# A change to a kernel

A Trainium2 kernel in raw Bass. Each change is traced through the code before it is run; then its result is given, and at the end why.

## The inputs

From the reference program:

~~~python
kernel_name = 'mk_prb_d2_jaxref_r4_68b412'
~~~

The reference program's inputs, by name, type and shape:

~~~text
L0_attn_x: float32 [2, 1024, 512]
L0_attn_W_q: float32 [512, 512]
L0_attn_W_k: float32 [512, 128]
L0_attn_W_v: float32 [512, 128]
L0_attn_W_o: float32 [512, 512]
L0_ffn_W1: float32 [2048, 512]
L0_ffn_W2: float32 [512, 2048]
L0_ffn_W3: float32 [2048, 512]
L1_attn_Wq: float32 [512, 2048]
L1_attn_Wk: float32 [512, 512]
L1_attn_Wv: float32 [512, 512]
L1_attn_Wo: float32 [2048, 512]
L1_attn_lam: float32 [16]
L1_ffn_Wr: float32 [512, 32]
L1_ffn_Wg: float32 [32, 512, 352]
L1_ffn_Wu: float32 [32, 512, 352]
L1_ffn_Wd: float32 [32, 352, 512]
L1_ffn_Wsg: float32 [512, 1408]
L1_ffn_Wsu: float32 [512, 1408]
L1_ffn_Wsd: float32 [1408, 512]
L1_ffn_Wse: float32 [512, 1]
~~~

## The kernel

This version passes the check below. Parts that the changes do not touch are left out, as marked.

~~~python
from contextlib import ExitStack
import numpy as np
import concourse.bass as bass
from concourse import mybir
F32 = mybir.dt.float32
F32R = mybir.dt.float32r
U32 = mybir.dt.uint32
ALU = mybir.AluOpType
ACT = mybir.ActivationFunctionType
AX = mybir.AxisListType
P = 128
BATCH, SEQ, D = 2, 1024, 512
T = BATCH * SEQ
NT = T // P
KD = D // P
CH = 512
NC = T // CH
EPS = 1e-5
# ... lines 19 to 21 left out
QB = SEQ // P
# ... lines 23 to 29 left out
E, TOPK, CAP, F1, FS = 32, 4, 64, 352, 1408
SLOTS = E * CAP
# ... lines 32 to 34 left out
CREDIT = 64
OOB = 1 << 20
SIGNALS = {
# ... lines 38 to 49 left out
def shape_constants():
# ... lines 51 to 67 left out
    before = (q < k).astype(np.float32)
    misc = np.concatenate([np.eye(P), h, band, before, np.ones((P, P))], axis=1)
    expert = np.tile(np.arange(E, dtype=np.float32), (P, NT, 1)).reshape(P, NT * E)
# ... lines 71 to 75 left out
def build(nc, ins, out):
    consts = {k: nc.inline_tensor(v, name="c_" + k) for k, v in shape_constants().items()}
    consts = {k: (v if isinstance(v, bass.AP) else v.ap()) for k, v in consts.items()}
# ... lines 79 to 82 left out
    v_dram = nc.dram_tensor("v_dram", [T, 2 * P], F32).ap()
    w2_dram = nc.dram_tensor("w2_dram", [P, F0 // P, D], F32).ap()
    with ExitStack() as top:
        used = {}
        def sb(ctx, name, shape, dt=F32):
            used[name] = used.get(name, 0) + 1
            return ctx.enter_context(nc.sbuf_tensor(name if used[name] == 1 else f"{name}_{used[name]}", shape, dt))
        def sem(name):
            return top.enter_context(nc.semaphore(name))
        bank = top.enter_context(nc.psum_tensor("bank", [P, 8, 512], F32))
        X = sb(top, "X", [P, NT, D])
# ... lines 94 to 105 stand in the diff
            env["xh"], env["xl"] = sb(moe, "xn_hi", [P, KD, T], F32R), sb(moe, "xn_lo", [P, KD, T], F32R)
            r = dict(slot=sb(moe, "slot", [P, NT, TOPK], U32), wk=sb(moe, "wk", [P, NT, TOPK]),
                     gshared=sb(moe, "gshared", [P, NT]))
            with ExitStack() as heads:
                r.update(v=sb(heads, "v1", [P, NT, 2 * P]), w=sb(heads, "w1", [P, KD, 2 * P]), row=sb(heads, "row", [P, D]))
                with ExitStack() as rows:
                    r["xn"] = sb(rows, "xn_rows", [P, NT, D])
# ... lines 113 to 234 stand in the diff
    nc, sb = env["nc"], env["sb"]
    with ExitStack() as ctx:
        t = dict(v=sb(ctx, "v0", [P, BATCH * QB, KV0, HD0]), wo=sb(ctx, "wo0", [P, KD, D]),
                 probs=sb(ctx, "probs", [P, 4, HPT, CH]))
        t["w2"] = t["probs"][:, :, :, :].rearrange("p c j (i n) -> p c (j i) n", n=CW)
        with ExitStack() as c2:
            project0(env, c2, t)
        heads0(env, t)
def project0(env, ctx, t):
    nc, xnT, bank, ident, sb, ins, S = (env[k] for k in ("nc", "xnT", "bank", "ident", "sb", "ins", "p0"))
# ... lines 245 to 254 left out
    with nc.Block() as block:
        @block.sync
        def _(sp):
            for c0, c1, name in ((0, D, "W_q"), (D, D + P, "W_k"), (D + P, D + 2 * P, "W_v")):
                sp.dma_start(w[:, :, c0:c1], ins["L0_attn_" + name].rearrange("(k p) n -> p k n", p=P)).then_inc(S["w"], 16)
            sp.dma_start(rope[:, :, :], env["consts"]["rope0"].rearrange("p (a s) -> p a s", a=2)).then_inc(S["w"], 16)
            sp.dma_start(t["wo"][:, :, :], ins["L0_attn_W_o"].rearrange("(k p) n -> p k n", p=P)).then_inc(S["wo"], 16)
            for c in range(D // CW):
                sp.dma_start(t["w2"][:, c, :, :], ins["L0_ffn_W2"].rearrange(
                    "(h p) d -> p h d", p=P)[:, :, c * CW:(c + 1) * CW]).then_inc(env["fw"]["given"], 16)
            for c in range(NC):
                wait(sp, S["hi"], (c + 1) * NR)
                sp.dma_start(env["qk"][0, :, :, c * CH:(c + 1) * CH], hi[:, c % 2, :, :].bitcast(F32)).then_inc(S[f"staged{c % 2}"], 16)
                wait(sp, S["lo"], (c + 1) * NR)
                sp.dma_start(env["qk"][1, :, :, c * CH:(c + 1) * CH], lo[:, c % 2, :, :].bitcast(F32)).then_inc(S[f"staged{c % 2}"], 16)
            for half in range(2):
                wait(sp, S[f"staged{half}"], 16 * NC)
            wait(sp, S["wo"], 16)
            wait(sp, env["fw"]["given"], 16 * (D // CW))
        @block.tensor
        def _(pe):
            wait(pe, S["w"], 64)
            for c in range(NC):
                for f in range(NF):
                    wait(pe, S["read"], c * NF + f - (1 if f < NF - 4 else 3))
                    for k in range(KD):
                        mm = pe.matmul(bank[:, f % 4, :], w[:, k, f * P:(f + 1) * P],
                                       xnT[:, k, c * CH:(c + 1) * CH], start=(k == 0), stop=(k == KD - 1))
                    mm.then_inc(S["proj"], 1)
                wait(pe, S["read"], c * NF + NF)
                wait(pe, S["v_taken"], c)
                for s in range(CH // P):
                    mm = pe.transpose(bank[:, 6, s * P:(s + 1) * P], vT[:, s * P:(s + 1) * P], ident)
                mm.then_inc(S["v_rows"], 1)
        @block.vector
        def _(dve):
            wait(dve, S["w"], 64)
            for c in range(NC):
                at = slice(c % 2 * CH, c % 2 * CH + CH)
# ... lines 294 to 313 left out
        def _(act):
            for c in range(NC):
                if c > 1:
                    wait(act, S[f"staged{c % 2}"], 32 * (c // 2))
                for f in range(NR):
                    wait(act, S["rotated"], c * NR + f + 1)
                    act.activation(hi[:, c % 2, f, :], rot[:, f % 2, :], ACT.Copy).then_inc(S["hi"], 1)
                wait(act, S["v_rows"], c + 1)
                act.activation(t["v"][:, c * (CH // P):(c + 1) * (CH // P), :, :],
                               bank[:, 6, :].rearrange("p (s j d) -> p s j d", j=KV0, d=HD0),
                               ACT.Copy).then_inc(S["v_taken"], 1)
        @block.gpsimd
        def _(pool):
            for c in range(NC):
                for f in range(NR):
                    wait(pool, S["hi"], c * NR + f + 1)
                    pool.tensor_tensor(lo[:, c % 2, f, :], rot[:, f % 2, :], hi[:, c % 2, f, :].bitcast(F32),
                                       ALU.subtract).then_inc(S["lo"], 1)
def heads0(env, t):
    nc, X, bank, ones, had, sb, S, F = (env[k] for k in ("nc", "X", "bank", "ones", "had", "sb", "h0", "fw"))
    scale = float(HD0) ** -0.5
    SUBS = CH // P
    R = 3 * HD0
# ... lines 337 to 341 left out
    with ExitStack() as ctx:
# ... lines 343 to 351 left out
        with nc.Block() as block:
            @block.sync
            def _(sp):
# ... lines 355 to 368 left out
                def part(j):
# ... lines 370 to 398 left out
            def _(pool):
# ... lines 400 to 408 left out
                def norm(V):
                    row = oT[:, V % (KD + 1), :]
# ... lines 411 to 413 left out
                def mix(n):
# ... lines 415 to 417 left out
                    src, dst = (buf.rearrange("p (g two h) n -> p g two h n", two=2, h=h)
# ... lines 419 to 424 left out
                    if h == 8:
                        at = slice(4 * (k % 2), 4 * (k % 2) + 4)
                        i0, i1, o = src[:, 0, 0, at, :], src[:, 0, 1, at, :], dst[:, 0, u, at, :]
                    else:
                        g = 8 // h
                        at = slice(g // 2 * (k % 2), g // 2 * (k % 2 + 1))
# ... lines 431 to 448 left out
            def _(pe):
# ... lines 450 to 475 left out
                def values(V, s):
                    b = V // (TURNS // BATCH)
                    wait(pe, S["exps"], 2 * (V * QB + s) + 2)
                    if s == 0:
                        wait(pe, S["o_taken"], V)
                    for j in range(HPT):
                        mm = pe.matmul(bank[HD0 * j:HD0 * (j + 1), 6, :], t["v"][:, b * QB + s, j, :],
                                       probs[:, s % BUFS, j, :], start=(s == 0), stop=(s == QB - 1),
                                       skip_group_check=True)
                    mm.then_inc(S["valued"], 1)
# ... lines 486 to 513 left out
                for V in range(TURNS):
                    cc = V // QT0
                    for s in range(QB):
                        U, q = HPT * V + LEAD + s // 2, s % 2 * 2
                        last = (V, s - 1) if s else (V - 1, QB - 1)
# ... lines 519 to 541 left out
            def _(dve):
# ... lines 543 to 561 left out
                def add(cc, q):
                    wait(dve, S["y"], cc * SUBS + q + 1)
                    row = X[:, cc * SUBS + q, :]
                    dve.tensor_tensor(row, row, bank[:, q % 2, :], ALU.add).then_inc(S["added"], 1)
# ... lines 566 to 590 left out
            def _(act):
# ... lines 592 to 599 left out
                def take_values(V):
                    wait(act, S["valued"], (V + 1) * QB)
                    if V > KD:
                        wait(act, S["y"], (V - KD - 1) // QT0 * SUBS + SUBS)
                    act.activation(oT[:, V % (KD + 1), :], bank[:, 6, :], ACT.Copy).then_inc(S["o_taken"], 1)
                def take_sums(V):
                    wait(act, S["weighed"], (V + 1) * QB // 2)
                    wait(act, S["normed"], V)
                    act.activation(den[:, :], bank[:, 7, :], ACT.Copy).then_inc(S["d_taken"], 1)
                for n in range(4 * (D // CW)):
                    wait(act, F["raw"], n + 1)
                    act.activation(t["w2"][:, n // 4, 4 * (n % 4):4 * (n % 4) + 4, :],
                                   bank[:, 2 + n % 4, :].rearrange("p (a n) -> p a n", n=CW),
                                   ACT.Copy).then_inc(F["flat"], 1)
                wait(act, F["kept"], 16 * (D // CW))
# ... lines 615 to 624 left out
def swiglu(env, tag, block, ctx, tiles, gate_up, wd, ready, ready_value, scale=None, gate=None,
           down=None, merge=None, split=None):
    nc, sb, X, bank, S = (env[k] for k in ("nc", "sb", "X", "bank", "f" + tag))
    xnT = env["xnT"]
    SUBS, G = CH // P, 2
    PER = 2 * G
    raw = sb(ctx, "up_raw" + tag, [P, 2, KD, G * P])
    lo = sb(ctx, "up_lo" + tag, [P, 2, 2, KD, G * P], F32R)
    hi = sb(ctx, "up_hi" + tag, [P, 2, 2, KD, G * P], F32R)
    dh = sb(ctx, "down_hi" + tag, [P, 2, G, D], F32R)
    dl = sb(ctx, "down_lo" + tag, [P, 2, G, D], F32R)
    if split is None:
        xh = sb(ctx, "x_hi" + tag, [P, 2, KD, CH], F32R)
        xl = sb(ctx, "x_lo" + tag, [P, 2, KD, CH], F32R)
    hid = sb(ctx, "hid" + tag, [P, 2, CH])
# ... lines 640 to 645 stand in the diff
            with engine.Fori(0, full) as i:
                emit(i, (G, G), False)
        else:
            for i in range(full):
                emit(i, (G, G), False)
        rest = tiles - full * PER
        emit(full, (min(G, rest), rest - min(G, rest)), True)
    def plan(i, sizes, last):
        first = 0
# ... lines 655 to 667 left out
    def _(sp):
        load(sp, 0, G)
        if down is not None:
            sp.dma_start(wd[:, :, :], down).then_inc(ready, 16)
        def emit(i, sizes, last):
            for a, size, first, nxt in plan(i, sizes, last):
                if nxt:
                    load(sp, *nxt[1:])
        turns(sp, emit)
        if merge is not None:
            merge.store(sp, lambda c: wait(sp, S["added"], merge.numbers * NC * SUBS - (NC - 1 - c) * SUBS))
    @block.tensor
    def _(pe):
        def emit(i, sizes, last):
            steps = [(a, size, first, c, h) for a, size, first, _ in plan(i, sizes, last)
                     for c in range(NC) for h in range(size)]
            def up(n):
                a, size, first, c, h = steps[n]
# ... lines 686 to 703 left out
            def down(n):
                a, size, first, c, h = steps[n]
# ... lines 706 to 731 left out
    def high(act, number, buffer, size):
        wait(act, S["raw"], number * 32 + 32)
        wait(act, S["y"], number * (G * NC) - G * NC)
        for m in range(2):
            act.activation(hi[:, buffer, m, :, 0:size * P], raw[:, m, :, 0:size * P],
                           ACT.Copy).then_inc(S["hi"], 1)
        if isinstance(number, int) and number == 0:
            act.wait_ge(ready, ready_value)
        act.activation(dh[:, buffer, 0:size, :], wd[:, ds(number * G, size), :], ACT.Copy).then_inc(S["hi"], 1)
    def low(pool, number, buffer, size):
        for m in range(2):
            wait(pool, S["hi"], number * 3 + m + 1)
            pool.tensor_tensor(lo[:, buffer, m, :, 0:size * P], raw[:, m, :, 0:size * P], hi[:, buffer, m, :, 0:size * P].bitcast(F32),
                               ALU.subtract).then_inc(S["split"], 1)
        wait(pool, S["hi"], number * 3 + 3)
        pool.tensor_tensor(dl[:, buffer, 0:size, :], wd[:, ds(number * G, size), :], dh[:, buffer, 0:size, :].bitcast(F32), ALU.subtract).then_inc(
            S["split"], 1)
    @block.scalar
    def _(act):
# ... lines 751 to 753 left out
        def emit(i, sizes, last):
            n = 0
            for a, size, first, nxt in plan(i, sizes, last):
                for c in range(NC):
                    for h in range(size):
                        at = i * (PER * NC) + n
                        wait(act, S["up"], at + 1)
                        wait(act, S["gated"], at - 1)
                        act.activation(sg[:, n % 2, :], bank[:, 2 * (n % 2), :], ACT.Sigmoid).then_inc(S["sig"], 1)
                        wait(act, S["hidden"], at + 1)
                        wait(act, S["y"], at - 1)
                        act.activation(hh[:, n % 2, :], hid[:, n % 2, :], ACT.Copy).then_inc(S["hid_hi"], 1)
# ... lines 766 to 772 left out
    def _(pool):
        low(pool, 0, 0, G)
        def emit(i, sizes, last):
            for a, size, first, nxt in plan(i, sizes, last):
                if merge is not None:
                    merge.gather(pool, i * 2 + a)
                if nxt:
                    low(pool, nxt[1], nxt[0], nxt[2])
        turns(pool, emit)
    @block.vector
    def _(dve):
# ... lines 784 to 786 left out
            merge.clear(dve)
        def emit(i, sizes, last):
            def add(a, c, done):
                if merge is not None:
                    merge.settled(dve)
                wait(dve, S["y"], i * (PER * NC) + done)
                for s in range(SUBS):
                    row = X[:, c * SUBS + s, :]
                    wait(dve, S["added"], (i * 2 + a) * (NC * SUBS) - NC * SUBS + c * SUBS + s + 1)
# ... lines 796 to 801 stand in the diff
                    for h in range(size):
                        at = i * (PER * NC) + n
                        wait(dve, S["sig"], at + 1)
                        wait(dve, S["hid_hi"], at - 1)
                        wait(dve, S["parts"], at - 1)
                        dve.tensor_tensor(hid[:, n % 2, :], bank[:, 2 * (n % 2), :], sg[:, n % 2, :],
                                          ALU.mult).then_inc(S["gated"], 1)
                        wait(dve, S["gated"], at + 1)
                        dve.tensor_tensor(hid[:, n % 2, :], bank[:, 2 * (n % 2) + 1, :], hid[:, n % 2, :],
                                          ALU.mult).then_inc(S["hidden"], 1)
                        wait(dve, S["hid_hi"], at + 1)
                        wait(dve, S["y"], at - 1)
                        dve.tensor_tensor(hl[:, n % 2, :], hid[:, n % 2, :], hh[:, n % 2, :].bitcast(F32),
                                          ALU.subtract).then_inc(S["parts"], 1)
# ... lines 816 to 821 left out
                        if merge is not None and h == size - 1:
                            group = (i * 2 + a) * NC + c
                            merge.add(dve, group, lambda: wait(dve, S["added"], group * SUBS))
                    pending = (a, c, n)
            add(*pending)
        turns(dve, emit)
def feed_forward0(env):
    nc, sb, ins = (env[k] for k in ("nc", "sb", "ins"))
    with ExitStack() as ctx:
        w2 = sb(ctx, "w2", [P, HT0, D])
        loaded = env["down_loaded"] = env["sem"]("down_loaded")
# ... lines 833 to 848 stand in the diff
        topi = sb(ctx, "topi", [P, NT, 8], U32)
        topf = sb(ctx, "topf", [P, NT, 8])
        hot = sb(ctx, "hot", [P, TOPK, NT, E])
        mask = sb(ctx, "mask", [P, NT, E])
        slotv = sb(ctx, "slotv", [P, NT, E])
        base = sb(ctx, "base", [P, NT, E])
        tmp = sb(ctx, "tmp", [P, NT, E])
        exps = sb(ctx, "exps", [P, NT, TOPK])
        sums = sb(ctx, "sums", [P, 2, NT])
        slotf = sb(ctx, "slotf", [P, NT, TOPK])
        ok = sb(ctx, "ok", [P, NT, TOPK])
# ... lines 860 to 931 stand in the diff
                    instruction.then_inc(chain, 1)
                    dve.wait_ge(chain, steps[0])
                dve.wait_ge(loaded, 16)
                dve.wait_ge(lg_s, 2)
                for n in range(NT):
                    ins_ = dve.max(top[:, n, :], log[:, n, 0:E])
                step(ins_)
                for n in range(NT):
                    ins_ = dve.max_index(topi[:, n, :], top[:, n, :], log[:, n, 0:E])
                step(ins_)
                step(dve.tensor_copy(topf[:, :, :], topi[:, :, :]))
                step(dve.tensor_tensor(slotf[:, :, :], top[:, :, 0:TOPK],
                                       top[:, :, 0:1].to_broadcast([P, NT, TOPK]), ALU.subtract))
                dve.sem_inc(ex, 1)
                for k in range(TOPK):
                    step(dve.tensor_tensor(hot[:, k], iota[:, :, :], topf[:, :, k:k + 1].to_broadcast([P, NT, E]),
                                           ALU.is_equal))
                step(dve.tensor_tensor(mask[:, :, :], hot[:, 0], hot[:, 1], ALU.add))
                step(dve.tensor_tensor(mask[:, :, :], mask[:, :, :], hot[:, 2], ALU.add))
                step(dve.tensor_tensor(mask[:, :, :], mask[:, :, :], hot[:, 3], ALU.add))
                dve.sem_inc(cnt, 1)
# ... lines 953 to 960 stand in the diff
                step(dve.scalar_tensor_tensor(out=slotv[:, :, :], in0=iota[:, :, :], scalar=float(CAP),
                                              in1=tmp[:, :, :], op0=ALU.mult, op1=ALU.add))
                dve.wait_ge(lg_s, 3)
                for k in range(TOPK):
                    step(dve.tensor_tensor(tmp[:, :, :], hot[:, k], slotv[:, :, :], ALU.mult))
                    step(dve.tensor_reduce(slotf[:, :, k], tmp[:, :, :], AX.X, ALU.add))
                step(dve.tensor_copy(r["slot"][:, :, :], slotf[:, :, :]))
                step(dve.tensor_scalar(ok[:, :, :], slotf[:, :, :], float(SLOTS), None, ALU.is_lt))
                step(dve.tensor_reduce(sums[:, 0, :], exps[:, :, :], AX.X, ALU.add))
# ... lines 970 to 973 left out
def attention1(env, r):
    nc, sb, ins = (env[k] for k in ("nc", "sb", "ins"))
# ... lines 976 to 989 left out
def project_keys_values(env, block, S, g, t):
    ins, xh, xl, bank, ident = (env[k] for k in ("ins", "xh", "xl", "bank", "ident"))
# ... lines 992 to 994 left out
    def _(sp):
        if g == 0:
            sp.dma_start(rope[:, :, :], env["consts"]["rope1"].rearrange("p (a s) -> p a s", a=2)).then_inc(S["lam"], 16)
            sp.dma_start(lam[:, :], ins["L1_attn_lam"].partition_broadcast(P)).then_inc(S["lam"], 16)
            for half in ("woraw", "wraw"):
                sp.wait_ge(S[half], CREDIT + 16 * NT // 2)
        else:
            sp.dma_start(v[:, :, :], env["v_dram"].rearrange("(n p) d -> p n d", p=P)).then_inc(S["kw"], 16)
            sp.wait_ge(S["kw"], CREDIT + 64)
    @block.tensor
    def _(pe):
        pe.wait_ge(S["klo"], CREDIT + g + 2)
        for c in range(NC):
            pe.wait_ge(S["qdone"], CREDIT + rounds + c - 1)
            for a in range(2):
                for k in range(KD):
                    for m, (l, r) in enumerate(PARTS):
                        mm = pe.matmul(bank[:, 2 * (c % 2) + a, :], (wl if l else wh)[:, 0, k, a * P:(a + 1) * P],
                                       (xl if r else xh)[:, k, c * CH:(c + 1) * CH], start=(k == 0 and m == 0),
                                       stop=(k == KD - 1 and m == 2))
            mm.then_inc(S["proj"], 1)
    @block.vector
    def _(dve):
        dve.wait_ge(S["khi"], CREDIT + g + 2)
        dve.tensor_tensor(wl[:, 0, :, :], w[:, :, :], wh[:, 0, :, :].bitcast(F32), ALU.subtract).then_inc(S["klo"], 1)
        if g == 0:
            dve.wait_ge(S["lam"], CREDIT + 32)
            dve.tensor_scalar(lam[:, :], lam[:, :], -1.0, None, ALU.mult).then_inc(S["lam"], 1)
        for c in range(NC):
            dve.wait_ge(S["proj"], CREDIT + rounds + c + 1)
            dve.wait_ge(S["qdone"], CREDIT + rounds + c)
            rotate(dve, S, bank[:, 2 * (c % 2), :], bank[:, 2 * (c % 2) + 1, :],
                   k_[:, 0, c * CH:(c + 1) * CH], k_[:, 1, c * CH:(c + 1) * CH],
                   rope[:, 0, (c % 2) * CH:(c % 2 + 1) * CH], rope[:, 1, (c % 2) * CH:(c % 2 + 1) * CH], tr,
                   (rounds + c) * 2, lambda n: n)
    @block.scalar
    def _(act):
        act.wait_ge(S["kw"], CREDIT + (48 if g else 32))
        act.activation(wh[:, 0, :, :], w[:, :, :], ACT.Copy).then_inc(S["khi"], 1)
def rotate(dve, S, first, second, out1, out2, cos, sin, tr, done, at, names=("cos", "qdone"), halves=(0, 1)):
    pa, pc = names
    for half in halves:
# ... lines 1037 to 1040 left out
        last = dve.tensor_tensor(o, tr[:, 2 * half, :], tr[:, 2 * half + 1, :], op)
        if half == 1:
            last.then_inc(S[pc], 1)
def attention1_heads(env, block, S, g, t, r):
    X, xh, xl, bank, ident, band, ins = (env[k] for k in ("X", "xh", "xl", "bank", "ident", "band", "ins"))
# ... lines 1046 to 1055 left out
    sent = env["sem"]("d_sent") if g == 0 else None
# ... lines 1057 to 1092 left out
    def _(pe):
# ... lines 1094 to 1106 left out
        def scores(p):
# ... lines 1108 to 1112 left out
            for a in range(2):
                for h in range(2):
                    rows = slice(SUB * h, SUB * (h + 1))
# ... lines 1116 to 1127 left out
        def weigh(p):
# ... lines 1129 to 1131 left out
            for h in range(2):
                for m in range(kn):
                    at = (2 * (p % 2) + h) * P
# ... lines 1135 to 1164 left out
    def _(dve):
# ... lines 1166 to 1171 left out
        def mask(p, h):
# ... lines 1173 to 1203 left out
        def add(p):
            n = p % NT
            dve.wait_ge(S["y"], CREDIT + one + p + 1)
            dve.tensor_tensor(X[:, n, :], X[:, n, :], bank[:, OUT, :], ALU.add).then_inc(S["added"], 1)
# ... lines 1208 to 1319 left out
def feed_forward1(env, r):
    nc, X, xh, xl, bank, ident, sb, sem, ins, S, R = (env[k] for k in ("nc", "X", "xh", "xl", "bank", "ident", "sb", "sem",
                                                                        "ins", "f1", "e"))
    HT, SUBS = FS // P, CH // P
# ... lines 1324 to 1332 left out
    with ExitStack() as ctx:
# ... lines 1334 to 1351 left out
        rows = wu[:, 0, :, :, :].rearrange("p j k f -> p (j k f)")[:, 0:2 * D]
        cy = [wg[:, 0, :, :, :].rearrange("p j k f -> p (j k f)")[:, 2 * D * m:2 * D * (m + 1)] for m in range(2)] + [rows]
        cy = [y.rearrange("p (i d) -> p i d", i=2) for y in cy]
        with nc.Block() as block:
# ... lines 1356 to 1538 left out
            def _(dve):
                def add(n):
# ... lines 1541 to 1620 left out
~~~

## The check

Each version is built for the chip and then run in the instruction-level simulator with its race detector on. The run must end, and the outputs must be finite and agree with the reference within bounds. A version can fail by a data race, a semaphore race, a deadlock, NaN or inf, wrong values, a read of memory that it has not written, or a refusal by the build. The simulator fills memory that was never written with NaN and refuses most reads of bytes that still belong to an earlier tile. The race detector takes semaphore waits and drains, with what follows from them, as order. Queue order serves between TensorE's matmuls and transposes, except in the row-tile case below; on another engine it does not order a compute instruction's write after an earlier compute instruction's read, whatever the distance. It also counts as data races, when nothing orders them, two engines on one PSUM bank and 32-partition quadrant, reads included; two matmuls from different row tiles of one tiling mode into one bank and quadrant; and two Pool instructions in which different Q7 cores both read or both write the same 16 partitions, the cores being counted from each operand's start partition. A wait on an engine's compute instruction covers its earlier compute instructions. Most reads of SBUF or PSUM bytes last written under another tensor's name are refused, padding included.

## Change 1, to the kernel above

~~~diff
--- before.py
+++ after.py
@@ -94,12 +94,13 @@
         misc = sb(top, "misc", [P, 6 * P])
         ident, had, band = misc[:, 0:P], misc[:, P:2 * P], misc[:, 2 * P:4 * P]
         before, ones = misc[:, 4 * P:5 * P], misc[:, 5 * P:6 * P]
-        env = dict(nc=nc, ins=ins, out=out, sb=sb, sem=sem, bank=bank, X=X, ident=ident, had=had,
+        moments1 = had[:, 0:2 * NT].rearrange("p (n a) -> p n a", a=2)
+        env = dict(nc=nc, ins=ins, out=out, sb=sb, sem=sem, bank=bank, X=X, moments1=moments1, ident=ident, had=had,
                    band=band, before=before, ones=ones, consts=consts, misc=misc, xe=xe_dram, ye=ye_dram, qk=qk_dram, w2=w2_dram, xn=xn_dram, v_dram=v_dram)
         env.update({kind: {n: sem(f"{kind}_{n}") for n in names.split()} for kind, names in SIGNALS.items()})
         with ExitStack() as layer0:
             env["xnT"] = sb(layer0, "xnT", [P, KD, T])
-            layer_norm(env, "0", first=True)
+            layer_norm0(env)
             attention0(env)
             feed_forward0(env)
         with ExitStack() as moe:
@@ -113,122 +114,77 @@
                     r.update(wr=sb(rows, "wr", [P, KD, E + 1]), wrh=sb(rows, "wr_hi", [P, KD, P], F32R),
                              wrl=sb(rows, "wr_lo", [P, KD, P], F32R), wv=sb(rows, "wv", [P, KD, 4 * P]),
                              wvh=sb(rows, "wv_hi", [P, KD, 4 * P], F32R), wvl=sb(rows, "wv_lo", [P, KD, 4 * P], F32R))
-                    layer_norm(env, "1", rows=r["xn"], r=r)
-                    route(env, r)
+                    normalise_and_route(env, r)
                 attention1(env, r)
             feed_forward1(env, r)
-def layer_norm(env, tag, first=False, rows=None, r=None):
-    nc, X, bank, ident = env["nc"], env["X"], env["bank"], env["ident"]
-    sem = env["sem"]
-    consts_loaded = sem("ln_consts" + tag) if first else None
-    x_loaded = [sem(f"ln_x{tag}_{c}") for c in range(4)] if first else []
-    if first:
-        env["ln"] = [sem("ln_" + n) for n in ("stats", "aggr", "var", "sd", "rstd", "xn", "xt", "taken")]
+def layer_norm0(env):
+    nc, X, bank, ident, sem = (env[k] for k in ("nc", "X", "bank", "ident", "sem"))
+    consts_loaded = sem("ln_consts0")
+    x_loaded = [sem(f"ln_x0_{c}") for c in range(4)]
+    env["ln"] = [sem("ln_" + n) for n in ("stats", "aggr", "var", "sd", "rstd", "xn", "xt", "taken")]
     stats_done, aggr_done, var_done, sd_done, rstd_done, xn_ready, xt_ready, xt_taken = env["ln"]
-    once, tiles = (0, 0) if first else (1, NT)
-    high_done = sem("ln_high" + tag) if rows is not None else None
     QL = len(x_loaded)
     with ExitStack() as ctx:
-        stats = env["sb"](ctx, "ln_stats" + tag, [P, NT, 6])
-        mv = env["sb"](ctx, "ln_mv" + tag, [P, NT, 2])
-        sd = env["sb"](ctx, "ln_sd" + tag, [P, 2, NT])
-        xn = rows if rows is not None else env["sb"](ctx, "ln_xn" + tag, [P, 2, D])
-        slots = NT if rows is not None else 2
-        if first:
-            zero, zero_set, zeroed = env["sb"](ctx, "zero", [P, D]), sem("d_z"), sem("d_zeroed")
+        stats = env["sb"](ctx, "ln_stats0", [P, NT, 6])
+        mv = env["sb"](ctx, "ln_mv0", [P, NT, 2])
+        sd = env["sb"](ctx, "ln_sd0", [P, 2, NT])
+        xn = env["sb"](ctx, "ln_xn0", [P, 2, D])
+        zero, zero_set, zeroed = env["sb"](ctx, "zero", [P, D]), sem("d_z"), sem("d_zeroed")
         block = ctx.enter_context(nc.Block())
-        if first:
-            @block.gpsimd
-            def _(pool):
-                for kind in SIGNALS:
-                    for s in env[kind].values():
-                        pool.sem_inc(s, CREDIT)
-                pool.memset(zero[:, :], 0.0).then_inc(zero_set, 1)
-                pool.wait_ge(zero_set, 1)
-                for m in range(SLOTS // P):
-                    pool.dma_start(env["xe"][m * P:(m + 1) * P, :], zero[:, :]).then_inc(zeroed, 16)
-                pool.wait_ge(zeroed, 16 * SLOTS // P)
-            @block.sync
-            def _(sp):
-                src = env["ins"]["L0_attn_x"].rearrange("b (n p) d -> p (b n) d", p=P)
-                sp.dma_start(env["misc"][:, :], env["consts"]["misc"]).then_inc(consts_loaded, 16)
-                for c in range(QL):
-                    n = NT // QL
-                    sp.dma_start(X[:, c * n:(c + 1) * n, :], src[:, c * n:(c + 1) * n, :]).then_inc(x_loaded[c], 16)
-        if rows is not None:
-            wr, wrh, wrl, wv, wvh, wvl = (r[k] for k in ("wr", "wrh", "wrl", "wv", "wvh", "wvl"))
-            H, ins = env["h1"], env["ins"]
-            router_in, router_high = r["router_in"], r["router_high"] = env["sem"]("r_in"), env["sem"]("r_high")
-            @block.sync
-            def _(sp):
-                sp.dma_start(wr[:, :, 0:E], ins["L1_ffn_Wr"].rearrange("(k p) n -> p k n", p=P)).then_inc(router_in, 16)
-                sp.dma_start(wr[:, :, E:], ins["L1_ffn_Wse"].rearrange("(k p) n -> p k n", p=P),
-                             allow_slow_non_contiguous=True).then_inc(router_in, 16)
-                sp.dma_start(wv[:, :, :], ins["L1_attn_Wv"].rearrange("(k p) n -> p k n", p=P)).then_inc(H["kw"], 16)
-            @block.gpsimd
-            def _(pool):
-                pool.memset(wrh[:, :, :].bitcast(F32), 0.0).then_inc(router_high, 1)
-                pool.memset(wrl[:, :, :].bitcast(F32), 0.0).then_inc(router_high, 1)
-                pool.wait_ge(router_high, 3)
-                pool.tensor_tensor(wrl[:, :, 0:E + 1], wr[:, :, :], wrh[:, :, 0:E + 1].bitcast(F32), ALU.subtract).then_inc(
-                    router_high, 1)
-                pool.wait_ge(H["khi"], CREDIT + 1)
-                pool.tensor_tensor(wvl[:, :, :], wv[:, :, :], wvh[:, :, :].bitcast(F32), ALU.subtract).then_inc(H["klo"], 1)
-        def low_part(dve, n):
-            dve.wait_ge(high_done, n + 1)
-            at = slice(n * P, (n + 1) * P)
-            dve.tensor_tensor(env["xl"][:, :, at], bank[:, n % 4, :].rearrange("p (k t) -> p k t", k=KD),
-                              env["xh"][:, :, at].bitcast(F32), ALU.subtract).then_inc(xt_taken, 1)
+        @block.gpsimd
+        def _(pool):
+            for kind in SIGNALS:
+                for s in env[kind].values():
+                    pool.sem_inc(s, CREDIT)
+            pool.memset(zero[:, :], 0.0).then_inc(zero_set, 1)
+            pool.wait_ge(zero_set, 1)
+            for m in range(SLOTS // P):
+                pool.dma_start(env["xe"][m * P:(m + 1) * P, :], zero[:, :]).then_inc(zeroed, 16)
+            pool.wait_ge(zeroed, 16 * SLOTS // P)
+        @block.sync
+        def _(sp):
+            src = env["ins"]["L0_attn_x"].rearrange("b (n p) d -> p (b n) d", p=P)
+            sp.dma_start(env["misc"][:, :], env["consts"]["misc"]).then_inc(consts_loaded, 16)
+            for c in range(QL):
+                n = NT // QL
+                sp.dma_start(X[:, c * n:(c + 1) * n, :], src[:, c * n:(c + 1) * n, :]).then_inc(x_loaded[c], 16)
         @block.vector
         def _(dve):
             for n in range(NT):
-                if first and n % (NT // QL) == 0:
+                if n % (NT // QL) == 0:
                     dve.wait_ge(x_loaded[n // (NT // QL)], 16)
                 dve.bn_stats(stats[:, n, :], X[:, n, :]).then_inc(stats_done, 1)
             for n in range(NT):
-                dve.wait_ge(stats_done, tiles + n + 1)
+                dve.wait_ge(stats_done, n + 1)
                 dve.bn_aggr(mv[:, n, :], stats[:, n, :]).then_inc(aggr_done, 1)
-            dve.wait_ge(aggr_done, tiles + NT)
+            dve.wait_ge(aggr_done, NT)
             dve.tensor_scalar(sd[:, 0, :], mv[:, :, 1], EPS, None, ALU.add).then_inc(var_done, 1)
-            dve.wait_ge(sd_done, once + 1)
+            dve.wait_ge(sd_done, 1)
             dve.reciprocal(sd[:, 0, :], sd[:, 1, :]).then_inc(rstd_done, 1)
-            dve.wait_ge(rstd_done, once + 1)
+            dve.wait_ge(rstd_done, 1)
             for n in range(NT):
-                if n >= slots:
-                    dve.wait_ge(xt_ready, tiles + n - slots + 1)
-                dve.tensor_scalar(xn[:, n % slots, :], X[:, n, :], mv[:, n, 0:1], sd[:, 0, n:n + 1],
+                if n >= 2:
+                    dve.wait_ge(xt_ready, n - 1)
+                dve.tensor_scalar(xn[:, n % 2, :], X[:, n, :], mv[:, n, 0:1], sd[:, 0, n:n + 1],
                                   ALU.subtract, ALU.mult).then_inc(xn_ready, 1)
-                if rows is not None and n >= 2:
-                    low_part(dve, n - 2)
-            if rows is not None:
-                low_part(dve, NT - 2)
-                low_part(dve, NT - 1)
         @block.tensor
         def _(pe):
-            if first:
-                pe.wait_ge(consts_loaded, 16)
+            pe.wait_ge(consts_loaded, 16)
             for n in range(NT):
-                pe.wait_ge(xn_ready, tiles + n + 1)
+                pe.wait_ge(xn_ready, n + 1)
                 if n >= 4:
-                    pe.wait_ge(xt_taken, tiles + n - 3)
+                    pe.wait_ge(xt_taken, n - 3)
                 for k in range(KD):
-                    mm = pe.transpose(bank[:, n % 4, k * P:(k + 1) * P], xn[:, n % slots, k * P:(k + 1) * P], ident)
+                    mm = pe.transpose(bank[:, n % 4, k * P:(k + 1) * P], xn[:, n % 2, k * P:(k + 1) * P], ident)
                 mm.then_inc(xt_ready, 1)
         @block.scalar
         def _(act):
-            act.wait_ge(var_done, once + 1)
+            act.wait_ge(var_done, 1)
             act.activation(sd[:, 1, :], sd[:, 0, :], ACT.Sqrt).then_inc(sd_done, 1)
-            if rows is not None:
-                act.wait_ge(router_in, 32)
-                act.wait_ge(router_high, 2)
-                act.activation(wrh[:, :, 0:E + 1], wr[:, :, :], ACT.Copy).then_inc(router_high, 1)
-                act.wait_ge(H["kw"], CREDIT + 16)
-                act.activation(wvh[:, :, :], wv[:, :, :], ACT.Copy).then_inc(H["khi"], 1)
             for n in range(NT):
-                act.wait_ge(xt_ready, tiles + n + 1)
-                to, done = (env["xnT"], xt_taken) if rows is None else (env["xh"], high_done)
-                act.activation(to[:, :, n * P:(n + 1) * P], bank[:, n % 4, :].rearrange("p (k t) -> p k t", k=KD),
-                               ACT.Copy).then_inc(done, 1)
+                act.wait_ge(xt_ready, n + 1)
+                act.activation(env["xnT"][:, :, n * P:(n + 1) * P], bank[:, n % 4, :].rearrange("p (k t) -> p k t", k=KD),
+                               ACT.Copy).then_inc(xt_taken, 1)
 def wait(engine, signal, count):
     engine.wait_ge(signal, count + CREDIT)
 def attention0(env):
@@ -640,6 +596,7 @@
     hh = sb(ctx, "hid_hi" + tag, [P, 2, CH], F32R)
     hl = sb(ctx, "hid_lo" + tag, [P, 2, CH], F32R)
     sg = sb(ctx, "sg" + tag, [P, 2, CH])
+    stats = sb(ctx, "ln_stats1", [P, SUBS, 6])
     def turns(engine, emit):
         full = (tiles - 1) // PER
         if merge is None:
@@ -796,6 +753,13 @@
                     factor = scale if gate is None else gate[:, c * SUBS + s:c * SUBS + s + 1]
                     dve.scalar_tensor_tensor(out=row, in0=bank[:, 4 + s, :], scalar=factor, in1=row,
                                              op0=ALU.mult, op1=ALU.add).then_inc(S["added"], 1)
+                if last and a == 1:
+                    for s in range(SUBS):
+                        wait(dve, S["added"], (i * 2 + a) * (NC * SUBS) + c * SUBS + s + 1)
+                        dve.bn_stats(stats[:, s, :], X[:, c * SUBS + s, :]).then_inc(env["ln"][0], 1)
+                    for s in range(SUBS):
+                        dve.wait_ge(env["ln"][0], NT + c * SUBS + s + 1)
+                        dve.bn_aggr(env["moments1"][:, c * SUBS + s, :], stats[:, s, :]).then_inc(env["ln"][1], 1)
             n, pending = 0, None
             for a, size, first, nxt in plan(i, sizes, last):
                 for c in range(NC):
@@ -833,16 +797,21 @@
         with nc.Block() as block:
             swiglu(env, "0", block, ctx, HT0, (ins["L0_ffn_W1"], ins["L0_ffn_W3"]), w2, loaded, 16,
                    scale=float(F0) ** -0.5, down=env["w2"])
-def route(env, r):
-    nc, xh, xl, bank, ident, sem, sb, ins = (env[k] for k in ("nc", "xh", "xl", "bank", "ident", "sem", "sb", "ins"))
+def normalise_and_route(env, r):
+    nc, X, xh, xl, bank, ident, sem, sb, ins = (env[k] for k in ("nc", "X", "xh", "xl", "bank", "ident", "sem", "sb", "ins"))
     W = E + 1
+    SUBS = CH // P
     H, kept = env["h1"], sem("r_kept")
-    wrh, wrl, wvh, wvl, v, v_away = (r[k] for k in ("wrh", "wrl", "wvh", "wvl", "v", "row"))
-    v_away = v_away[:, :].rearrange("p (a n) -> p a n", a=2)
+    xn, wr, wrh, wrl, wv, wvh, wvl, v = (r[k] for k in ("xn", "wr", "wrh", "wrl", "wv", "wvh", "wvl", "v"))
+    v_away = r["row"][:, :].rearrange("p (a n) -> p a n", a=2)
     loaded, lgT, lgT_s, lg, lg_s, cnt, chain, ex = (sem("r_" + n) for n in
                                                     ("loaded", "lgT", "lgTs", "lg", "lgs", "cnt", "chain", "exp"))
+    router_in, router_high, high_done = sem("r_in"), sem("r_high"), sem("ln_high")
+    stats_done, aggr_done, var_done, sd_done, rstd_done, xn_ready, xt_ready, xt_taken = env["ln"]
     with ExitStack() as ctx:
-        logT = r["wv"][0:W, :, :].rearrange("p k n -> p (k n)")
+        logT = wv[0:W, :, :].rearrange("p k n -> p (k n)")
+        mv = env["moments1"]
+        sd = sb(ctx, "ln_sd1", [P, 2, NT])
         log = sb(ctx, "log", [P, NT, W])
         iota = sb(ctx, "iota", [P, NT, E])
         top = sb(ctx, "top", [P, NT, 8])
@@ -860,72 +829,178 @@
         with nc.Block() as block:
             @block.sync
             def _(sp):
-                sp.dma_start(iota[:, :, :], env["consts"]["expert"].rearrange("p (n e) -> p n e", e=E)).then_inc(loaded, 16)
-                sp.dma_start(env["xn"].rearrange("(n p) d -> p n d", p=P), r["xn"][:, :, :]).then_inc(kept, 16)
-                sp.dma_start(r["w"][:, :, :], ins["L1_attn_Wk"].rearrange("(k p) n -> p k n", p=P)[:, :, 0:2 * P]).then_inc(
-                    H["kw"], 16)
-                for n in range(NT):
+                def keep_rows(c):
+                    at = slice(c * SUBS, (c + 1) * SUBS)
+                    sp.wait_ge(xn_ready, NT + SUBS * (c + 1))
+                    sp.dma_start(env["xn"].rearrange("(n p) d -> p n d", p=P)[:, at, :], xn[:, at, :]).then_inc(kept, 16)
+                def keep_values(n):
                     sp.wait_ge(H["vtaken"], CREDIT + n + 1)
                     sp.dma_start(env["v_dram"][n * P:(n + 1) * P, :], v_away[:, n % 2, :]).then_inc(
                         H["wraw" if n % 2 else "woraw"], 16)
+                sp.dma_start(wr[:, :, 0:E], ins["L1_ffn_Wr"].rearrange("(k p) n -> p k n", p=P)).then_inc(router_in, 16)
+                sp.dma_start(wr[:, :, E:], ins["L1_ffn_Wse"].rearrange("(k p) n -> p k n", p=P),
+                             allow_slow_non_contiguous=True).then_inc(router_in, 16)
+                sp.dma_start(wv[:, :, :], ins["L1_attn_Wv"].rearrange("(k p) n -> p k n", p=P)).then_inc(H["kw"], 16)
+                sp.dma_start(iota[:, :, :], env["consts"]["expert"].rearrange("p (n e) -> p n e", e=E)).then_inc(loaded, 16)
+                sp.dma_start(r["w"][:, :, :], ins["L1_attn_Wk"].rearrange("(k p) n -> p k n", p=P)[:, :, 0:2 * P]).then_inc(
+                    H["kw"], 16)
+                keep_rows(0)
+                keep_rows(1)
+                for n in range(NT):
+                    if n in (1, 3):
+                        keep_rows(2 + n // 2)
+                    keep_values(n)
                 sp.wait_ge(loaded, 16)
-                sp.wait_ge(kept, 16)
+                sp.wait_ge(kept, 16 * NC)
             @block.tensor
             def _(pe):
-                def values(n):
-                    pe.wait_ge(H["vtaken"], CREDIT + n - 3)
+                def turn_rows(n):
+                    pe.wait_ge(xn_ready, NT + n + 1)
+                    if n >= 3:
+                        pe.wait_ge(xt_taken, NT + n - 2)
                     for k in range(KD):
-                        for part, (x, w) in enumerate(((xh, wvh), (xh, wvl), (xl, wvh))):
-                            mm = pe.matmul(bank[:, n % 4, :], x[:, k, n * P:(n + 1) * P], w[:, k, :],
-                                           start=(k == 0 and part == 0), stop=(k == KD - 1 and part == 2))
-                    mm.then_inc(H["vrows"], 1)
-                pe.wait_ge(r["router_high"], 4)
-                for c in range(NC):
+                        mm = pe.transpose(bank[:, n % 3, k * P:(k + 1) * P], xn[:, n, k * P:(k + 1) * P], ident)
+                    mm.then_inc(xt_ready, 1)
+                def logits(c):
+                    if c == 0:
+                        pe.wait_ge(router_high, 4)
+                    pe.wait_ge(xt_taken, NT + SUBS * (c + 1))
+                    pe.wait_ge(lgT_s, c)
                     for k in range(KD):
                         for part, (w, x) in enumerate(((wrh, xh), (wrh, xl), (wrl, xh))):
-                            mm = pe.matmul(bank[:, c, :], w[:, k, :], x[:, k, c * CH:(c + 1) * CH],
+                            mm = pe.matmul(bank[:, 3, :], w[:, k, :], x[:, k, c * CH:(c + 1) * CH],
                                            start=(k == 0 and part == 0), stop=(k == KD - 1 and part == 2))
                     mm.then_inc(lgT, 1)
-                for c in range(NC):
+                def turn_logits(c):
                     pe.wait_ge(lgT_s, c + 1)
-                    for s in range(CH // P):
-                        n = c * (CH // P) + s
+                    for s in range(SUBS):
+                        n = c * SUBS + s
                         mm = pe.transpose(bank[:, 4 + c // 2, (n % 8) * W:(n % 8 + 1) * W],
                                           logT[:, n * P:(n + 1) * P], ident[0:W, 0:W])
                     mm.then_inc(lg, 1)
-                pe.wait_ge(H["klo"], CREDIT + 1)
-                for n in range(6):
+                def values(n):
+                    if n == 0:
+                        pe.wait_ge(H["klo"], CREDIT + 1)
+                    pe.wait_ge(H["vtaken"], CREDIT + n - 1)
+                    for k in range(KD):
+                        for part, (x, w) in enumerate(((xh, wvh), (xh, wvl), (xl, wvh))):
+                            mm = pe.matmul(bank[:, 6 + n % 2, :], x[:, k, n * P:(n + 1) * P], w[:, k, :],
+                                           start=(k == 0 and part == 0), stop=(k == KD - 1 and part == 2))
+                    mm.then_inc(H["vrows"], 1)
+                n = 0
+                for c in range(NC):
+                    for s in range(SUBS):
+                        turn_rows(c * SUBS + s)
+                    while n < (0, 1, 3, 5)[c]:
+                        values(n)
+                        n += 1
+                    logits(c)
+                    if c:
+                        turn_logits(c - 1)
+                while n < 6:
                     values(n)
+                    n += 1
+                turn_logits(NC - 1)
+                while n < 13:
+                    values(n)
+                    n += 1
                 pe.wait_ge(cnt, 1)
-                pe.matmul(bank[:, 6, :], env["before"], mask[:, :, :], start=True, stop=True).then_inc(lg, 1)
-                pe.matmul(bank[:, 7, :], env["ones"], mask[:, :, :], start=True, stop=True).then_inc(lg, 1)
-                for n in range(6, NT):
+                pe.wait_ge(lg_s, 2)
+                pe.matmul(bank[:, 4, :], env["before"], mask[:, :, :], start=True, stop=True).then_inc(lg, 1)
+                pe.matmul(bank[:, 5, :], env["ones"], mask[:, :, :], start=True, stop=True).then_inc(lg, 1)
+                while n < NT:
                     values(n)
+                    n += 1
+            @block.gpsimd
+            def _(pool):
+                pool.memset(wrh[:, :, :].bitcast(F32), 0.0).then_inc(router_high, 1)
+                pool.memset(wrl[:, :, :].bitcast(F32), 0.0).then_inc(router_high, 1)
+                pool.wait_ge(router_high, 3)
+                pool.tensor_tensor(wrl[:, :, 0:E + 1], wr[:, :, :], wrh[:, :, 0:E + 1].bitcast(F32), ALU.subtract).then_inc(
+                    router_high, 1)
+                pool.wait_ge(H["khi"], CREDIT + 1)
+                pool.tensor_tensor(wvl[:, :, :], wv[:, :, :], wvh[:, :, :].bitcast(F32), ALU.subtract).then_inc(H["klo"], 1)
             @block.scalar
             def _(act):
-                def take(n):
-                    act.wait_ge(H["vrows"], CREDIT + n + 1)
-                    act.wait_ge(H["wraw" if n % 2 else "woraw"], CREDIT + 16 * (n // 2))
-                    act.activation(v[:, n, :], bank[:, n % 4, 0:2 * P], ACT.Copy)
-                    act.activation(v_away[:, n % 2, :], bank[:, n % 4, 2 * P:4 * P], ACT.Copy).then_inc(H["vtaken"], 1)
-                for c in range(NC):
+                def root(c):
+                    at = slice(c * SUBS, (c + 1) * SUBS)
+                    act.wait_ge(var_done, 1 + c + 1)
+                    act.activation(sd[:, 1, at], sd[:, 0, at], ACT.Sqrt).then_inc(sd_done, 1)
+                def take_rows(n):
+                    act.wait_ge(xt_ready, NT + n + 1)
+                    act.activation(xh[:, :, n * P:(n + 1) * P], bank[:, n % 3, :].rearrange("p (k t) -> p k t", k=KD),
+                                   ACT.Copy).then_inc(high_done, 1)
+                def take_logits(c):
+                    if c == 0:
+                        act.wait_ge(H["klo"], CREDIT + 1)
                     act.wait_ge(lgT, c + 1)
-                    act.activation(logT[:, c * CH:(c + 1) * CH], bank[0:W, c, :], ACT.Copy).then_inc(lgT_s, 1)
-                for g in range(2):
+                    act.activation(logT[:, c * CH:(c + 1) * CH], bank[0:W, 3, :], ACT.Copy).then_inc(lgT_s, 1)
+                def take_turned(g):
                     act.wait_ge(lg, 2 * (g + 1))
                     act.activation(log[:, 8 * g:8 * g + 8, :],
                                    bank[:, 4 + g, 0:8 * W].rearrange("p (n e) -> p n e", e=W),
                                    ACT.Copy).then_inc(lg_s, 1)
-                for n in range(6):
-                    take(n)
+                def take_values(n):
+                    act.wait_ge(H["vrows"], CREDIT + n + 1)
+                    act.wait_ge(H["wraw" if n % 2 else "woraw"], CREDIT + 16 * (n // 2))
+                    act.activation(v[:, n, :], bank[:, 6 + n % 2, 0:2 * P], ACT.Copy)
+                    act.activation(v_away[:, n % 2, :], bank[:, 6 + n % 2, 2 * P:4 * P], ACT.Copy).then_inc(H["vtaken"], 1)
+                for c in range(NC):
+                    root(c)
+                act.wait_ge(router_in, 32)
+                act.wait_ge(router_high, 2)
+                act.activation(wrh[:, :, 0:E + 1], wr[:, :, :], ACT.Copy).then_inc(router_high, 1)
+                act.wait_ge(H["kw"], CREDIT + 16)
+                act.activation(wvh[:, :, :], wv[:, :, :], ACT.Copy).then_inc(H["khi"], 1)
+                for n in range(2 * SUBS):
+                    take_rows(n)
+                take_logits(0)
+                take_values(0)
+                for c in range(2, NC):
+                    for s in range(SUBS):
+                        take_rows(c * SUBS + s)
+                    take_values(2 * c - 3)
+                    take_values(2 * c - 2)
+                    take_logits(c - 1)
+                take_turned(0)
+                take_values(5)
+                take_logits(NC - 1)
+                take_turned(1)
+                for n in range(6, 13):
+                    take_values(n)
                 act.wait_ge(ex, 1)
                 act.activation(exps[:, :, :], slotf[:, :, :], ACT.Exp).then_inc(lg_s, 1)
                 act.wait_ge(lg_s, 3)
                 act.activation(r["gshared"][:, :], log[:, :, E], ACT.Sigmoid).then_inc(lg_s, 1)
-                for n in range(6, NT):
-                    take(n)
+                for n in range(13, NT):
+                    take_values(n)
             @block.vector
             def _(dve):
+                def moments(c):
+                    at = slice(c * SUBS, (c + 1) * SUBS)
+                    dve.wait_ge(aggr_done, NT + SUBS * (c + 1))
+                    dve.tensor_scalar(sd[:, 0, at], mv[:, at, 1], EPS, None, ALU.add).then_inc(var_done, 1)
+                def inverse(c):
+                    at = slice(c * SUBS, (c + 1) * SUBS)
+                    dve.wait_ge(sd_done, 1 + c + 1)
+                    dve.reciprocal(sd[:, 0, at], sd[:, 1, at]).then_inc(rstd_done, 1)
+                def low_part(n):
+                    dve.wait_ge(high_done, n + 1)
+                    at = slice(n * P, (n + 1) * P)
+                    dve.tensor_tensor(xl[:, :, at], bank[:, n % 3, :].rearrange("p (k t) -> p k t", k=KD),
+                                      xh[:, :, at].bitcast(F32), ALU.subtract).then_inc(xt_taken, 1)
+                for c in range(NC):
+                    moments(c)
+                for c in range(NC):
+                    inverse(c)
+                for n in range(NT):
+                    dve.wait_ge(rstd_done, 1 + n // SUBS + 1)
+                    dve.tensor_scalar(xn[:, n, :], X[:, n, :], mv[:, n, 0:1], sd[:, 0, n:n + 1],
+                                      ALU.subtract, ALU.mult).then_inc(xn_ready, 1)
+                    if n >= 2:
+                        low_part(n - 2)
+                low_part(NT - 2)
+                low_part(NT - 1)
                 steps = [0]
                 def step(instruction):
                     steps[0] += 1
@@ -953,8 +1028,8 @@
                 dve.wait_ge(lg, NC + 2)
                 step(dve.memset(base[:, 0, :], 0.0))
                 for n in range(1, NT):
-                    step(dve.tensor_tensor(base[:, n, :], bank[:, 7, (n - 1) * E:n * E], base[:, n - 1, :], ALU.add))
-                step(dve.tensor_tensor(base[:, :, :], bank[:, 6, :].rearrange("p (n e) -> p n e", e=E),
+                    step(dve.tensor_tensor(base[:, n, :], bank[:, 5, (n - 1) * E:n * E], base[:, n - 1, :], ALU.add))
+                step(dve.tensor_tensor(base[:, :, :], bank[:, 4, :].rearrange("p (n e) -> p n e", e=E),
                                        base[:, :, :], ALU.add))
                 step(dve.tensor_scalar(tmp[:, :, :], base[:, :, :], float(CAP), float(OOB), ALU.is_ge, ALU.mult))
                 step(dve.tensor_tensor(tmp[:, :, :], tmp[:, :, :], base[:, :, :], ALU.add))
~~~

### Trace

1. The diff, in order.
- `moments1` becomes a view of `had[:, 0:2 * NT]`, inside `misc`.
- `layer_norm` shrinks to `layer_norm0`, with counts from 0.
- The layer-1 norm and `route` merge into `normalise_and_route`, one block instead of two.
- `swiglu` gains `stats` [P, 4, 6], and `bn_stats`/`bn_aggr` after the last adds, on `ln[0]` and `ln[1]`.
- SP in the merged block issues the wr, wse, Wv, iota and Wk loads, then `keep_rows` and `keep_values`.
- PE uses banks 0-2 for row transposes, 3 for logits, 4/5 for turned logits and then counts, 6/7 for values.
- Pool, ACT and DVE take over the removed norm's work. The counting reads move to banks 5 and 4.

2. `moments1` overwrites 32 columns of the Hadamard matrix. Is `had` still needed? Among the printed lines it is unpacked in `heads0`, whose block ends before `feed_forward0`. `attention1_heads` and `feed_forward1` unpack other names. The bytes stay under the name `misc`, and the fp32 view is legal for VectorE. Nothing printed reads `had` later.

3. Is `last and a == 1` reached for all 16 rows? `w2` has 16 rows per column chunk, so `HT0` = 16, full = 3, and the last emit is i = 3 with sizes (2, 2). a = 1 covers c = 0..3, and the final `add(*pending)` stays inside that emit. For c = 0, s = 0 the wait is 7·16 + 0 + 1 = 113, the add just issued. For c = 3, s = 3 it is 128, the last add. `bn_stats` therefore reads finished rows.

4. `stats[:, s, :]` is reused from c to c + 1. Does `bn_stats` overwrite it while `bn_aggr` still reads? Before `bn_stats` at c = 1, s = 0, DVE waits for `added` 117. That increment comes from a DVE instruction issued after all four `bn_aggr` of c = 0, and a wait on an instruction covers earlier ones. `stats_done` runs 16 to 32 and `aggr_done` likewise, with waits `NT + ...`. The write after read is ordered.

5. Space during routing, per partition: X 32768, misc 3072, xn_hi and xn_lo 65536, slot/wk/gshared 576, v1/w1/row 22528, xn_rows 32768, wr and its halves 4624, wv and its halves 24576, together 186448. The inner tensors: sd 128, log 2112, iota 2048, three tops 1536, hot 8192, four of 2048, exps/sums/slotf/ok 896, together 23104. The total is 209552 bytes against about 208 KiB, so these fit.

6. `layer_norm0`: with n >= 2 the wait is `xt_ready` n − 1, so slot n % 2 is free. `xt_taken` n − 3 frees bank n % 4. It finishes with var, sd and rstd at 1, and xn, xt and taken at 16. Layer 1 waits at `1 + c + 1` and `NT + ...`, which agrees.

7. Row transposes: for n = 3 PE waits `xt_taken` 17, the low part of tile 0, which itself waited for `high_done` 1. ACT's and DVE's reads of bank 0 are thus both done before PE reuses it. At n = 15 the wait is 29, tile 12, the same bank.

8. Can the interleaving deadlock? PE: rows 0-3, logits(0), rows 4-7, values(0), logits(1). logits(1) needs `lgT_s` 1. ACT takes rows 0-7 and then logits(0), so it arrives. ACT's take_values(2) needs `woraw` 16 from keep_values(0), which follows keep_rows(1) at `xn_ready` 24; that is reachable. take_values(3) needs keep_values(1), behind keep_rows(2) at 28. DVE reaches tile 11 after low_part(8), and take_rows(8) precedes on ACT. keep_rows(3) at 32 needs low_part(12), after take_rows(12), which ACT issues before take_values(3). logits(3) needs `lgT_s` 3, and take_logits(2) follows take_values(4), which PE has issued. No cycle appears.

9. Banks 4 and 5: the count matmuls wait for `lg_s` 2, after both take_turned reads. Values wait `vtaken` n − 1, so bank 6 + n % 2 has been emptied of n − 2; the second ACT copy's increment covers the first. logT overlays `wv`: take_logits(0) waits for `klo` CREDIT + 1, so Pool's read of `wv` is over, and ACT's own earlier read follows from `khi`.

10. The removed block boundary also has waits to account for. SP now issues, with no wait between them: `sp.dma_start(wv[:, :, :], ...).then_inc(H["kw"], 16)`, the iota load on `loaded`, and `sp.dma_start(r["w"][:, :, :], ...).then_inc(H["kw"], 16)`. ACT has `act.wait_ge(H["kw"], CREDIT + 16)` and then reads `wv` into `wvh`. Does 16 identify the Wv load? Before, Wk was issued in `route`'s block, after the norm's block had ended with ACT past that wait. Now both DMAs are in flight while the count climbs from 64 to 96, and 80 can be made of increments from either.

11. Does queue order rescue it? Both go from SP. The Trainium skill's page on DMA states that completion is not FIFO per issuing engine, and warns that two DMAs in flight sharing one semaphore let a wait for the first pass early on the second's increments. No semaphore wait lies between the two `dma_start` lines; the first SP wait, `xn_ready` in keep_rows(0), comes after Wk. ACT's preceding waits on `router_in` 32 and `router_high` 2 say nothing about Wv. The wait at CREDIT + 16 can therefore be met by different increments, and the `wvh` copy may read `wv` before it lands.

12. The neighbours for comparison: `router_in` carries two loads but is waited at its full 32, and `kept` at 16·NC. For `woraw`/`wraw`, keep_values(n) follows `vtaken` n + 1, which follows ACT's wait for DMA n − 2, so only one is in flight each. Only `kw` is waited at a partial count.

13. The moments, pipeline order, banks and space hold. The one fault is the shared `kw` semaphore, present on every schedule because both DMAs are issued unconditionally. The forecast is a semaphore race at ACT's wait on `kw`; the unordered read of `wv` is the data race behind it and ranks second.

Verdict before the run: it fails with a semaphore race (chance of passing: 9 in 100).

### Result

The version failed with a semaphore race.

~~~text
SemaphoreRace: Activation (I-10190) waits for semaphore $164 h1_kw >= 80, which can be met by SP (I-9738) (incremented it to 80) and also by SP (I-9740) (incremented it to 96): on hardware the wait may pass after either.
~~~

## Trying a fix

Steps 10 and 11 found it: SP I-9738 (Wv) brings `h1_kw` to 80, I-9740 (Wk) to 96; Activation's wait is 80. SP must await 80 before Wk. Likewise, any second `swiglu` would meet layer-1 `ln[0]` waits with old counts; restrict those moments to tag "0".

~~~diff
--- before.py
+++ after.py
@@ -754,5 +754,5 @@
                     dve.scalar_tensor_tensor(out=row, in0=bank[:, 4 + s, :], scalar=factor, in1=row,
                                              op0=ALU.mult, op1=ALU.add).then_inc(S["added"], 1)
-                if last and a == 1:
+                if tag == "0" and last and a == 1:
                     for s in range(SUBS):
                         wait(dve, S["added"], (i * 2 + a) * (NC * SUBS) + c * SUBS + s + 1)
@@ -843,4 +843,5 @@
                 sp.dma_start(wv[:, :, :], ins["L1_attn_Wv"].rearrange("(k p) n -> p k n", p=P)).then_inc(H["kw"], 16)
                 sp.dma_start(iota[:, :, :], env["consts"]["expert"].rearrange("p (n e) -> p n e", e=E)).then_inc(loaded, 16)
+                sp.wait_ge(H["kw"], CREDIT + 16)
                 sp.dma_start(r["w"][:, :, :], ins["L1_attn_Wk"].rearrange("(k p) n -> p k n", p=P)[:, :, 0:2 * P]).then_inc(
                     H["kw"], 16)
~~~

Wk's increment now follows the Wv increment that Activation counts, so it cannot stand in for it, and the later wait at CREDIT + 32 still gets both. SP's new wait depends only on its own earlier Wv load, so it closes no cycle. The tag test keeps all sixteen layer-1 moments and stops stale-count waits in a likely shared-expert call. The remaining risk is an unseen hazard in left-out lines or one hidden by the first report. Chance of passing: 77 in 100.

The patched version passed the check.

The run confirms that the two edits together pass; the patched version was not run on a chip. The new SP wait cures the `kw` fault, but gives up the overlap of Wv with Wk and holds `keep_rows` behind Wv; a semaphore of its own for Wv would keep the overlap. The `tag == "0"` test rests on a guess at left-out calls of `swiglu`.

## Why change 1 failed

A wait for a count names one DMA only if the increments that it does not count come after the wait, or after the increments that it counts; this is the simulator's semaphore order. Before the change Wk was issued in `route`'s block, after the norm block in which ACT had made its wait on `kw`.

A chip would be exposed too: the Trainium skill's DMA page says that two DMAs in flight on one semaphore can let a wait pass before the first has landed, seen on trn2 as stale reads. ACT would then copy a partly loaded `wv` into `wvh` (not run).

The trace in hindsight. The forecast was right, by the right cause: steps 10 and 11 decided it. Step 12 is false in "Only `kw` is waited at a partial count": the stores of `keep_values` are waited in parts too, as at `CREDIT + 16 * (n // 2)` on `woraw`, though there only one DMA is in flight at a time, as the step itself says. Step 8's order of rows, values and logits holds on recount, and so does step 5's total of 209552 bytes. The result settles the doubt over `kw`; the run of the patched version shows that banks, space and the moments, with the tag test in place, pass this check. Step 2 rested partly on left-out lines for later readers of `had`. Step 13's "The one fault" was not shown either: steps 3 and 4 traced the moments only in the printed call of `swiglu`, with tag "0", and the patch changed that code as well.

To carry over. When two blocks are merged, look for DMAs that used to be issued on either side of the boundary and share a semaphore: a wait at the first one's count needs the second one's increment ordered after that wait or after the increments that it counts; otherwise wait for the full count of both, as on `router_in`, or give one of them a semaphore of its own.
